# Macaron block: expert feed-forward, state-space mixer, second expert feed-forward

A Trainium2 kernel in raw Bass, and a series of changes to it. Each change is traced through the code, then its result is given.

The kernel holds 32 tiles of 128 tokens in `X` and handles them in eight blocks of four tiles, first through `fa`, then through the mixer, then through `fb`. Each engine runs its own program, on TensorE, ScalarE, VectorE and GpSimd with the first and last block unrolled and the six between in a `Fori` loop, and only semaphore counts order one engine against another. In the mixer, TensorE fills two PSUM banks through the `ring` slots and uses `decp`, `pxp`, `hp`, `yp` and `op` for decays, transposed inputs, state, output and projection. ScalarE empties the ring, together with VectorE for `T0` and `T1`, and applies the activations, VectorE does the scans, the convolution taps and the update of `X`, and GpSimd builds half of each matrix and the root-mean-square factor `yr`. A tile ends with `pe_out`, `dve_mean_square`, `pool_rms` and `dve_final`, which pass it along by `mx["op"]`, `mx["yv"]`, `mx["yr"]` and `mx["fin"]`.

## The inputs

The reference program's inputs, by name, type and shape:

~~~text
L0_attn_hidden_states: float32 [16, 256, 256]
L0_attn_W_in: float32 [256, 1064]
L0_attn_conv_w: float32 [544, 4]
L0_attn_conv_b: float32 [544]
L0_attn_A_log: float32 [8]
L0_attn_D_skip: float32 [8]
L0_attn_dt_bias: float32 [8]
L0_attn_norm_w: float32 [512]
L0_attn_W_out: float32 [512, 256]
L0_ffn_Wg: float32 [2, 256]
L0_ffn_W0a: float32 [512, 256]
L0_ffn_b0a: float32 [512]
L0_ffn_W0b: float32 [256, 512]
L0_ffn_b0b: float32 [256]
L0_ffn_W1a: float32 [512, 256]
L0_ffn_b1a: float32 [512]
L0_ffn_W1b: float32 [256, 512]
L0_ffn_b1b: float32 [256]
~~~

## The kernel

This version passes the check below. Parts that the changes do not touch are left out, as marked.

~~~python
from contextlib import ExitStack
import concourse.bass as bass
from concourse import mybir
F32 = mybir.dt.float32
F32R = mybir.dt.float32r
ALU = mybir.AluOpType
ACT = mybir.ActivationFunctionType
P = 128
BATCH, SEQ, D = 16, 256, 256
TOKENS = BATCH * SEQ
BLOCK = 512
NBLK = TOKENS // BLOCK
TPB = BLOCK // P
SPB = BLOCK // SEQ
NTILE = TOKENS // P
KD = D // P
FF = 512
NEXP = 2
HT = NEXP * FF // P
DI = 512
NQ = DI // P
NH, HD = 8, 64
NS = 16
TAPS = 4
EPS = 1e-5
W_X, W_G, W_BC, W_DT, W_COLS = 0, DI, 2 * DI, 2 * DI + P, 2 * DI + P + NH
C_ROW = 32
# ... lines 28 to 31 left out
K_ID, K_TRI, K_SUF, K_MASK, K_NF, K_END = 0, 4 * P, 5 * P, 6 * P, 10 * P, 10 * P + 1
A_LOW, A_HIGH = 60.0, 28.7
FAST = 200.0
def macaron(nc, x, wa, wb, win, wout, params, consts, bout, out):
    ctx = ExitStack()
    with ctx:
        def sb(name, cols, dt=F32):
            return ctx.enter_context(nc.sbuf_tensor(name, [P, cols], dt))
        def sem(name):
            return ctx.enter_context(nc.semaphore(name))
        X = sb("X", NTILE * D)[:, :].rearrange("p (n d) -> p n d", d=D)
# ... lines 43 to 88 left out
        DEC = sb("DEC", 4 * NTILE * NH)
# ... lines 90 to 93 left out
        M0 = sb("M0", NH * P)
        yg0 = sb("yg0", BLOCK)
        bsel = yg0[:, 0:D]
        sq0 = sb("sq0", BLOCK)
        scores = sb("scores", BLOCK)
        bt = sb("bt", BLOCK)
        part = bt[:, :].rearrange("p (n d) -> p n d", d=D)
        ct = sb("ct", BLOCK)
        bct = sb("bct", TPB * NS)
        bw = stage[:, (3 * NQ + 2) * BLOCK:(3 * NQ + 2) * BLOCK + SPB * P]
        cp = sb("cp", SPB * P)
        cpt = sb("cpt", SPB * P)
# ... lines 106 to 108 left out
        eA = sb("eA", 4 * NH)
        with nc.sbuf_tensor("hid_hi", [P, HT * BLOCK], F32R) as hh, nc.sbuf_tensor("hid_lo", [P, HT * BLOCK], F32R) as hl:
            hid_hi = hh[:, :].rearrange("p (k n) -> p k n", k=HT)
            hid_lo = hl[:, :].rearrange("p (k n) -> p k n", k=HT)
        gated_hi, gated_lo = sb("gated_hi", 2 * BLOCK, F32R), sb("gated_lo", 2 * BLOCK, F32R)
        y_hi, y_lo = ([g[:, n * BLOCK:(n + 1) * BLOCK] for n in range(2)] for g in (gated_hi, gated_lo))
        xt_last = tuple(g[:, :].rearrange("p (k n) -> p k n", k=KD) for g in (gated_hi, gated_lo))
        M = [M0, sb("M1", NH * P)]
        yg = [yg0, sb("yg1", BLOCK)]
        sq = [sq0, sb("sq1", BLOCK)]
        ssq = [sb(f"ssq{n}", P) for n in range(2)]
        conv_space = sb("conv_space", 6 * BLOCK)
        raw = hid + [conv_space[:, n * BLOCK:(n + 1) * BLOCK] for n in range(3)]
        acc = [stage[:, (3 * NQ + n) * BLOCK:(3 * NQ + n + 1) * BLOCK] for n in range(2)] + [
            conv_space[:, n * BLOCK:(n + 1) * BLOCK] for n in range(3, 6)]
        bank = [ctx.enter_context(nc.psum_tensor(f"bank{n}", [P, 512], F32)) for n in range(8)]
        ring, l2p, l1p = bank[0:2], bank[2:4], bank[4:6]
        gatep, dtp = bank[6], bank[7]
        gate_rows, dt_rows = ct[:, :], M0[:, 0:BLOCK]
        decp, pxp, hp, yp, op = bank[2:4], bank[4], bank[5], bank[6], bank[7]
        s_prm, s_cst, s_bo, s_wa, s_wb, s_wi, s_wo, s_out = (
            sem(n) for n in ("params_in", "consts_in", "biases_in", "wa_in", "wb_in", "wi_in", "wo_in", "stored"))
        s_x = [sem(f"x_in{n}") for n in range(NBLK)]
        s_id = sem("identity_in")
        w_scaled, w_hi, w_lo = sem("w_scaled"), sem("w_hi"), sem("w_lo")
        s_const, bias_half = sem("const_set"), sem("bias_half")
        def Phase(name, events):
            return {e: sem(f"{name}_{e}") for e in events}
        norm_events = ("bn", "mv", "stats", "rstd", "xn", "xt", "xhi", "xlo")
        ffn_events = norm_events + (
            "gate_rows", "gate_sb", "gate", "gate_read", "picked", "masks", "l1", "act", "hhi", "hlo", "l2", "xb0", "xb",
            "half", "comb", "dt_rows", "dt_sb", "dt", "dt_read", "mvkept")
        fa = Phase("ffn1", ffn_events)
        fb = Phase("ffn2", ffn_events)
# ... lines 143 to 154 left out
        def pool_rstd(g, f, s, dst):
            g.wait_ge(f["stats"], s + 1)
            g.tensor_tensor(dst, veps[:, :], mhalf[:, :], ALU.pow).then_inc(f["rstd"], 1)
        def dve_apply(v, f, s, blk, mean, rs, first):
            v.wait_ge(f["rstd"], s + 1)
            if not first:
                v.wait_ge(f["xt"], 2 * s)
            for t in range(TPB):
                ins = v.tensor_scalar(xn[:, t, :], X[:, blk * TPB + t, :], mean(t), rs(t),
                                      ALU.subtract, ALU.mult)
            ins.then_inc(f["xn"], 1)
        def pe_turn(pe, f, s, first, banks=ring):
            pe.wait_ge(f["xn"], s + 1)
            for k in range(KD):
                if not first:
                    pe.wait_ge(f["xlo"], 2 * s - 1 + k)
                for t in range(TPB):
                    ins = pe.transpose(banks[k][:, t * P:(t + 1) * P], xn[:, t, k * P:(k + 1) * P], ident)
                ins.then_inc(f["xt"], 1)
        def act_hi(a, f, s, banks=ring, dst=xt_hi):
            for k in range(KD):
                a.wait_ge(f["xt"], 2 * s + k + 1)
                a.activation(dst[:, k, :], banks[k][:, :], ACT.Copy).then_inc(f["xhi"], 1)
        def dve_lo(v, f, s, banks=ring, hi=xt_hi, dst=xt_lo):
            for k in range(KD):
                v.wait_ge(f["xhi"], 2 * s + k + 1)
                v.tensor_tensor(dst[:, k, :], banks[k][:, :], hi[:, k, :].bitcast(F32),
                                ALU.subtract).then_inc(f["xlo"], 1)
        def product(pe, dst, lhs, rhs, ks):
            ks = list(ks)
            for n, k in enumerate(ks):
                pe.matmul(dst, lhs(0, k), rhs(0, k), start=(n == 0), stop=False)
                pe.matmul(dst, lhs(0, k), rhs(1, k), start=False, stop=False)
                ins = pe.matmul(dst, lhs(1, k), rhs(0, k), start=False, stop=(n == len(ks) - 1))
            return ins
        xt = (xt_hi, xt_lo)
        wa2, wb2, wi2, wo2, wg2 = (wa_hi, wa_lo), (wb_hi, wb_lo), (wi_hi, wi_lo), (wo_hi, wo_lo), (wg_hi, wg_lo)
        hid2, y2 = (hid_hi, hid_lo), (y_hi, y_lo)
        def own(dt, i):
            return 2 * i - 1 if dt else i
        def pe_gate(pe, f, i, dt, first):
            s = 0 if first else own(dt, i)
            pe.wait_ge(f["xlo"], 2 * s + 2)
            if not first:
                pe.wait_ge(f["gate_read"], i)
            product(pe, gatep[0:NEXP, :], lambda a, k: wg2[a][:, k, :], lambda a, k: xt[a][:, k, :],
                    range(KD)).then_inc(f["gate_rows"], 1)
        def pe_ffn(pe, f, i, dt, first, last):
            if dt or not first:
                pe_gate(pe, f, i, dt, first)
            for m in range(HT):
                if not (first and m < 2):
                    pe.wait_ge(f["act"], i * HT + m - 1)
                ins = product(pe, l1p[m % 2][:, :], lambda a, k: wa2[a][:, k, m * P:(m + 1) * P],
                              lambda a, k: xt[a][:, k, :], range(KD))
                ins.then_inc(f["l1"], 1)
                if m == 0:
                    pe_columns(pe, f, "gate", i, gatep, gate_rows, NEXP)
            if dt and not first:
                pe_turn(pe, f, 2 * i, False)
            if dt and first:
                pe.wait_ge(w_lo, 4)
            for t in range(TPB):
                if not (first and t < 2):
                    pe.wait_ge(f["comb"], i * TPB + t - 1)
                for e in range(NEXP):
                    if t == 0:
                        pe.wait_ge(f["hlo"], i * HT + 4 * e + 4)
                    ins = product(pe, l2p[t % 2][:, e * D:(e + 1) * D],
                                  lambda a, k: hid2[a][:, k, t * P:(t + 1) * P],
                                  lambda a, k: wb2[a][:, k, :], range(4 * e, 4 * e + 4))
                ins.then_inc(f["l2"], 1)
                if dt and not first and t == 1:
                    pe_columns(pe, f, "dt", i - 1, dtp, dt_rows, NH)
                if t == 0:
                    if dt and not first:
                        pe_dt(pe, f, 2 * i, i - 1)
                    if not last:
                        pe_turn(pe, f, own(dt, i + 1), False)
                    elif dt:
                        pe_turn_mix(pe, 0, True)
        def pe_columns(pe, f, what, b, bank, rows, n):
            pe.wait_ge(f[what + "_sb"], b + 1)
            for t in range(TPB):
                ins = pe.matmul(bank[:, t * n:(t + 1) * n], rows[0:n, t * P:(t + 1) * P], ident[0:n, 0:n],
                                start=True, stop=True)
            ins.then_inc(f[what], 1)
        def pe_dt(pe, f, s, b, xt=xt):
            pe.wait_ge(f["xlo"], 2 * s + 2)
            pe.wait_ge(f["dt_read"], b)
            product(pe, dtp[0:NH, :], lambda a, k: wi2[a][:, k, W_DT:W_DT + NH], lambda a, k: xt[a][:, k, :],
                    range(KD)).then_inc(f["dt_rows"], 1)
        def act_rows(a, f, what, b, bank, rows, n):
            a.wait_ge(f[what + "_rows"], b + 1)
            a.activation(rows[0:n, :], bank[0:n, :], ACT.Copy).then_inc(f[what + "_sb"], 1)
        def act_ffn(a, f, i, dt, first, last):
            act_rows(a, f, "gate", i, gatep, gate_rows, NEXP)
            for m in range(HT):
                n = i * HT + m
                a.wait_ge(f["l1"], n + 1)
                if not (first and m < 2):
                    a.wait_ge(f["hlo"], n - 1)
                func = ACT.Gelu if m < HT // NEXP else ACT.Relu
                a.activation(hid[m % 2], l1p[m % 2][:, :], func, bias=prm[:, Q_B0 + m:Q_B0 + m + 1]).then_inc(f["act"], 1)
                a.wait_ge(f["act"], n + 1)
                a.activation(hid_hi[:, m, :], hid[m % 2], ACT.Copy).then_inc(f["hhi"], 1)
            if dt and not first:
                act_hi(a, f, 2 * i)
                act_rows(a, f, "dt", i - 1, dtp, dt_rows, NH)
            if not last:
                act_hi(a, f, own(dt, i + 1))
        def dve_ffn(v, f, i, dt, first, last):
            v.wait_ge(f["gate"], i + 1)
# ... lines 268 to 275 left out
            def lo(m):
                v.wait_ge(f["hhi"], i * HT + m + 1)
                v.tensor_tensor(hid_lo[:, m, :], hid[m % 2], hid_hi[:, m, :].bitcast(F32),
                                ALU.subtract).then_inc(f["hlo"], 1)
            def combine(t):
                n = i * TPB + t
                v.wait_ge(f["l2"], n + 1)
                v.wait_ge(f["xb"], n + 1)
                v.scalar_tensor_tensor(out=part[:, t % 2, :], in0=l2p[t % 2][:, 0:D], scalar=m0h[:, t:t + 1],
                                       in1=xb[:, t, :], op0=ALU.mult, op1=ALU.add).then_inc(f["half"], 1)
                v.wait_ge(f["half"], n + 1)
                v.scalar_tensor_tensor(out=X[:, i * TPB + t, :], in0=l2p[t % 2][:, D:2 * D], scalar=m1h[:, t:t + 1],
                                       in1=part[:, t % 2, :], op0=ALU.mult, op1=ALU.add).then_inc(f["comb"], 1)
# ... lines 289 to 316 left out
        def dve_stats_own(v, f, s, blk, first=False):
            def there():
                if f is fa:
                    if isinstance(blk, int):
                        v.wait_ge(s_x[blk], 16)
                    else:
                        for n in range(NBLK):
                            v.wait_ge(s_x[n], 16)
                else:
                    v.wait_ge(mx["fin"], (blk + 1) * TPB if isinstance(blk, int) else NTILE)
            dve_stats(v, f, s, blk, mv, there)
        def dve_apply_own(v, f, s, blk, first=False):
            dve_apply(v, f, s, blk, lambda t: mv[:, t, 0:1], lambda t: rstd[:, t:t + 1], first)
        def dve_stats_mixer(v, f, i, s=None):
            b = i - 1
            dve_stats(v, f, 2 * i if s is None else s, b, mvm,
                      lambda: v.wait_ge(f["comb"], i * TPB))
            v.tensor_copy(mv2[:, bass.ds(b * TPB, TPB), :], mvm[:, :, :]).then_inc(f["mvkept"], 1)
        def dve_apply_mixer(v, f, s, b, first=False):
            v.wait_ge(f["mvkept"], b + 1)
            dve_apply(v, f, s, b, lambda t: mv2[:, b * TPB + t, 0:1],
                      lambda t: rstd2[:, bass.ds(b * TPB + t, 1)], first)
        def dve_dt_read(v, f, b):
            v.wait_ge(f["dt"], b + 1)
            v.tensor_copy(dt_raw[:, bass.ds(b * TPB * NH, TPB * NH)], dtp[:, 0:TPB * NH]).then_inc(f["dt_read"], 1)
        def pool_ffn(g, f, i, dt, first, last):
            if dt and not first:
# ... lines 344 to 357 left out
        def blocks(eng, step):
            step(0, True, False)
            with eng.Fori(1, NBLK - 1) as i:
                step(i, False, False)
            step(NBLK - 1, False, True)
# ... lines 363 to 367 left out
        SLOTS = ["T0", "T1", "BC", "x0", "x1", "x2", "x3", "S", "BCT", "g0", "g1", "CPT", "g2", "g3"]
        CONVS = ["BC", "x0", "x1", "x2", "x3"]
        PER = len(SLOTS) // 2
        def slot(i, what):
            j = SLOTS.index(what)
            return j % 2, i * PER + j // 2
        def fill(pe, sl, first=False):
            b, n = sl
            if not first:
                pe.wait_ge(free[b], n)
            return ring[b], full[b]
        def filled(eng, sl):
            b, n = sl
            eng.wait_ge(full[b], n + 1)
            return ring[b], free[b]
        def emptied(eng, sl):
            b, n = sl
            eng.wait_ge(free[b], n + 1)
        def pe_inproj(pe, sl, col, first=False):
            dst, done = fill(pe, sl, first)
            product(pe, dst[:, :], lambda a, k: wi2[a][:, k, col:col + P],
                    lambda a, k: xt[a][:, k, :], range(KD)).then_inc(done, 1)
        def pe_turn_mix(pe, i, first):
            pe.wait_ge(mx["xn"], i + 1)
            for k in range(KD):
                dst, done = fill(pe, slot(i, f"T{k}"), first)
                for t in range(TPB):
                    ins = pe.transpose(dst[:, t * P:(t + 1) * P], xn[:, t, k * P:(k + 1) * P], ident)
                ins.then_inc(done, 1)
        def pe_conv_in(pe, i, n):
            if n == 0:
                for k in range(KD):
                    emptied(pe, slot(i, f"T{k}"))
            pe_inproj(pe, slot(i, CONVS[n]), W_X + (n - 1) * P if n else W_BC)
        def pe_decay(pe, i, c, first):
            for half in range(2):
                if c == 0 and half == 0:
                    pe.wait_ge(mx["dec"], i + 1)
                if not (first and c == 0):
                    pe.wait_ge(mx["scan"], (i * TPB + c) * 2 + half - 1)
                for h in range(4):
                    ins = pe.transpose(decp[half][:, h * P:(h + 1) * P],
                                       dec_b[:, 0, c, 4 * half + h:4 * half + h + 1].broadcast_to([P, P]), ident)
                ins.then_inc(mx["decp"], 1)
        def pe_px(pe, i, c, first):
            if c == 0:
                pe.wait_ge(mx["silu"], (i + 1) * NQ)
            if not (first and c == 0):
                pe.wait_ge(mx["xdt"], i * TPB + c)
            for q in range(NQ):
                ins = pe.transpose(pxp[:, q * P:(q + 1) * P], xs[:, q, c * P:(c + 1) * P], ident)
            ins.then_inc(mx["px"], 1)
        def pe_state(pe, i, s, first):
            c = 2 * s
            pe.wait_ge(mx["xdt"], i * TPB + c + 1)
            if s == 0:
                pe.wait_ge(mx["bwcp"], i + 1)
            if not (first and s == 0):
                pe.wait_ge(mx["hst"], i * SPB + s)
            pe.matmul(hp[:, :], bw[:, s * P:(s + 1) * P], xdt[c % 2], start=True, stop=True).then_inc(mx["hp"], 1)
        def pe_y(pe, i, c, first):
# ... lines 429 to 434 left out
            if c % 2:
                pe.wait_ge(mx["hst"], i * SPB + c // 2 + 1)
                emptied(pe, slot(i, "CPT"))
            for q in range(NQ):
                if c % 2:
                    pe.matmul(yp[:, q * P:(q + 1) * P], hst[:, q * P:(q + 1) * P],
# ... lines 441 to 447 left out
        def pe_out(pe, n, b, first=False):
            if not first:
                pe.wait_ge(mx["fin"], n)
            pe.wait_ge(mx["ssq"], n + 1)
            pe.matmul(op[:, D:D + 1], ssq[b][:, :], ones[:, :], start=True, stop=True)
            pe.wait_ge(mx["ylo"], n + 1)
            product(pe, op[:, 0:D], lambda a, k: y2[a][b][:, k * P:(k + 1) * P],
                    lambda a, k: wo2[a][:, k, :], range(NQ)).then_inc(mx["op"], 1)
        def pe_mix(pe, i, first, last):
            n0 = i * TPB
            dst, done = fill(pe, slot(i, "S"))
            dst_t, done_t = fill(pe, slot(i, "BCT"))
            pe.wait_ge(mx["bcsilu"], i + 1)
            for c in range(TPB):
                ins = pe.matmul(dst[:, c * P:(c + 1) * P], bt[0:NS, c * P:(c + 1) * P], ct[0:NS, c * P:(c + 1) * P],
                                start=True, stop=True)
            ins.then_inc(done, 1)
            for c in range(TPB):
                src = ct if c % 2 else bt
                ins = pe.transpose(dst_t[:, c * NS:(c + 1) * NS], src[0:NS, c * P:(c + 1) * P], ident[0:NS, 0:NS])
            ins.then_inc(done_t, 1)
            pe_px(pe, i, 0, first)
            if not first:
                pe_decay(pe, i, 0, first)
            for q in range(2):
                pe_inproj(pe, slot(i, f"g{q}"), W_G + q * P)
            if first:
                pe_tail(pe)
                pe_decay(pe, i, 0, first)
            dst, done = fill(pe, slot(i, "CPT"))
            pe.wait_ge(mx["bwcp"], i + 1)
            for s in range(SPB):
                ins = pe.transpose(dst[:, s * P:(s + 1) * P], cp[:, s * P:(s + 1) * P], ident)
            ins.then_inc(done, 1)
            for c in range(TPB):
                if c % 2 == 0:
                    pe_state(pe, i, c // 2, first)
                if c + 1 < TPB:
                    pe_px(pe, i, c + 1, first)
                    pe_decay(pe, i, c + 1, first)
                if c == 0:
                    for q in range(2, NQ):
                        pe_inproj(pe, slot(i, f"g{q}"), W_G + q * P)
                    if not last:
                        pe_turn_mix(pe, i + 1, False)
                elif c < 3 and not last:
                    pe_conv_in(pe, i + 1, 2 * c - 1)
                pe_y(pe, i, c, first)
                if 0 < c < 3 and not last:
                    pe_conv_in(pe, i + 1, 2 * c)
                if not (first and c == 0):
                    pe_out(pe, n0 + c - 1, (c - 1) % 2, first and c == 1)
                if c == 0 and not last:
                    pe_conv_in(pe, i + 1, 0)
                if c == 1 and last:
                    emptied(pe, slot(i, "g2"))
                    emptied(pe, slot(i, "g3"))
                    pe_turn(pe, fb, 0, True)
            if last:
                pe.wait_ge(mx["ysum"], NTILE)
                pe_gate(pe, fb, 0, False, True)
                pe_out(pe, n0 + TPB - 1, 1)
        def conv_rows(n):
            return slice(0, C_ROW + NS) if n == 0 else slice(0, P)
        def tap_count(i, n, back):
            return i * 5 * 3 + (n // 2 * 6 + (back - 1) * 2 + n % 2 + 1 if n < 4 else 12 + back)
        def act_raw(a, i, n, first):
            src, done = filled(a, slot(i, CONVS[n]))
            r = conv_rows(n)
            if not first:
                if n == 0:
                    a.wait_ge(mx["bcsilu"], i)
                else:
                    a.wait_ge(mx["silu"], (i - 1) * NQ + n)
            cw = Q_CW + n * TAPS
            a.activation(raw[n][r, :], src[r, :], ACT.Copy)
            a.activation(acc[n][r, :], src[r, :], ACT.Identity, bias=prm[r, Q_CB + n:Q_CB + n + 1],
                         scale=prm[r, cw + 3:cw + 4]).then_inc(done, 1)
        def dve_tap(v, i, n, back):
            if back == 1:
                emptied(v, slot(i, CONVS[n]))
            else:
                v.wait_ge(mx["tap"], tap_count(i, n, back - 1))
            r = conv_rows(n)
            rows = raw[n][r, :].rearrange("p (s t) -> p s t", s=SPB)
            accs = acc[n][r, :].rearrange("p (s t) -> p s t", s=SPB)
            w = Q_CW + n * TAPS + 3 - back
            v.scalar_tensor_tensor(out=accs[:, :, back:], in0=rows[:, :, 0:SEQ - back], scalar=prm[r, w:w + 1],
                                   in1=accs[:, :, back:], op0=ALU.mult, op1=ALU.add).then_inc(mx["tap"], 1)
        def act_silu_bc(a, i, first):
            a.wait_ge(mx["tap"], tap_count(i, 0, 3))
            if not first:
                b, n = slot(i - 1, "BCT")
                a.wait_ge(full[b], n + 1)
            a.activation(bt[0:NS, :], acc[0][0:NS, :], ACT.Silu)
            a.activation(ct[0:NS, :], acc[0][C_ROW:C_ROW + NS, :], ACT.Silu).then_inc(mx["bcsilu"], 1)
        def act_silu_x(a, i, q, first):
            a.wait_ge(mx["tap"], tap_count(i, 1 + q, 3))
            if not first:
                if q == 0:
                    a.wait_ge(mx["px"], i * TPB)
                a.wait_ge(mx["xd"], (i - 1) * NQ + q + 1)
            a.activation(xs[:, q, :], acc[1 + q], ACT.Silu).then_inc(mx["silu"], 1)
        def act_xd(a, i, q, first):
            if not first and q == 0:
                a.wait_ge(mx["ysum"], i * TPB)
            a.wait_ge(mx["silu"], i * NQ + q + 1)
            a.activation(xd[:, q, :], xs[:, q, :], ACT.Copy, scale=prm[:, Q_DS + q:Q_DS + q + 1]).then_inc(mx["xd"], 1)
        def act_gate(a, i, q, first):
            src, done = filled(a, slot(i, f"g{q}"))
            if not first and q == 0:
                a.wait_ge(mx["yg"], i * TPB)
            a.activation(gs[:, q, :], src[:, :], ACT.Silu).then_inc(done, 1)
        def act_copy(a, i, what, dst, cols, wait):
            src, done = filled(a, slot(i, what))
            wait()
            a.activation(dst, src[:, 0:cols], ACT.Copy).then_inc(done, 1)
        def act_out(a, i, c, first):
            n = i * TPB + c
            if not (first and c < 2):
                a.wait_ge(mx["ssq"], n - 1)
            a.wait_ge(mx["yg"], n + 1)
            a.activation(sq[c % 2][:, :], yg[c % 2][:, :], ACT.Square).then_inc(mx["sq"], 1)
            if not (first and c < 2):
                a.wait_ge(mx["op"], n - 1)
            a.activation(y_hi[c % 2], yg[c % 2][:, :], ACT.Copy).then_inc(mx["yhi"], 1)
        def act_xt_hi(a, i, first):
            for k in range(KD):
                src, _ = filled(a, slot(i, f"T{k}"))
                if k == 0 and not first:
                    b, n = slot(i - 1, "g3")
                    a.wait_ge(full[b], n + 1)
                a.activation(xt_hi[:, k, :], src[:, :], ACT.Copy).then_inc(mx["xhi"], 1)
        def dve_xt_lo(v, i):
            for k in range(KD):
                v.wait_ge(mx["xhi"], 2 * i + k + 1)
                b, _ = slot(i, f"T{k}")
                v.tensor_tensor(xt_lo[:, k, :], ring[b][:, :], xt_hi[:, k, :].bitcast(F32),
                                ALU.subtract).then_inc(free[b], 1)
        def act_ahead(a, i, c, first):
            if c == 0:
                act_xt_hi(a, i, first)
                act_raw(a, i, 0, first)
            elif c == 1:
                act_raw(a, i, 1, first)
                act_raw(a, i, 2, first)
            elif c == 2:
                act_silu_bc(a, i, first)
                act_raw(a, i, 3, first)
                act_raw(a, i, 4, first)
            else:
                for q in range(NQ):
                    act_silu_x(a, i, q, first)
        def act_mix(a, i, first, last):
            def scores_free():
                if not first:
                    for half in range(2):
                        a.wait_ge(mm[half], i * TPB)
            act_copy(a, i, "S", scores[:, :], BLOCK, scores_free)
            def bct_free():
                if not first:
                    a.wait_ge(mx["bwcp"], i)
            act_copy(a, i, "BCT", bct[:, :], TPB * NS, bct_free)
            act_gate(a, i, 0, first)
            act_gate(a, i, 1, first)
            if first:
                act_tail(a)
            def cpt_free():
                if not first:
                    a.wait_ge(mx["yp"], i * TPB)
            act_copy(a, i, "CPT", cpt[:, :], SPB * P, cpt_free)
            for q in range(NQ):
                act_xd(a, i, q, first)
            act_gate(a, i, 2, first)
            act_gate(a, i, 3, first)
            for c in range(TPB):
                if c % 2 == 0 and not last:
                    act_ahead(a, i + 1, c, False)
                act_out(a, i, c, first)
                if c % 2 and not last:
                    act_ahead(a, i + 1, c, False)
                if c == 1 and last:
                    act_hi(a, fb, 0)
        def dve_scan_half(v, i, c, half, first):
            n = (i * TPB + c) * 2 + half
            v.wait_ge(mx["decp"], n + 1)
            if not (first and c == 0):
                v.wait_ge(mm[half], i * TPB + c)
            v.tensor_tensor_scan(decay[half][:, :], decp[half][:, :], ident4, 0.0,
                                 ALU.mult, ALU.add).then_inc(mx["scan"], 1)
        def matrix(eng, i, c, half, first):
            n = i * TPB + c
            if c == 0:
                emptied(eng, slot(i, "S"))
            if not (first and c < 2):
                eng.wait_ge(mx["yp"], n - 1)
            eng.wait_ge(mx["scan"], 2 * n + half + 1)
            eng.tensor_tensor(M[c % 2][:, half * 4 * P:(half + 1) * 4 * P].rearrange("p (h t) -> p h t", h=4),
                              decay[half][:, :].rearrange("p (h t) -> p h t", h=4),
                              scores[:, c * P:(c + 1) * P].unsqueeze(1).broadcast_to([P, 4, P]),
                              ALU.mult).then_inc(mm[half], 1)
        def dve_xdt(v, i, c, first):
            n = i * TPB + c
            v.wait_ge(mx["px"], n + 1)
            if not (first and c < 2):
                v.wait_ge(mx["yp"], n - 1)
            v.tensor_tensor(xdt[c % 2].rearrange("p (h d) -> p h d", h=NH),
                            pxp[:, :].rearrange("p (h d) -> p h d", h=NH),
                            dec_b[:, 1, c, :].unsqueeze(2).broadcast_to([P, NH, HD]), ALU.mult).then_inc(mx["xdt"], 1)
        def dve_scaled_bc(v, i, first):
            emptied(v, slot(i, "BCT"))
            if not first:
                v.wait_ge(mx["hp"], i * SPB)
            for s in range(SPB):
                for dst, c, kind in ((bw, 2 * s, 3), (cp, 2 * s + 1, 2)):
                    ins = v.tensor_tensor(dst[:, s * P:(s + 1) * P].rearrange("p (h n) -> p h n", h=NH),
                                          bct[:, c * NS:(c + 1) * NS].unsqueeze(1).broadcast_to([P, NH, NS]),
                                          dec_b[:, kind, c, :].unsqueeze(2).broadcast_to([P, NH, NS]), ALU.mult)
            ins.then_inc(mx["bwcp"], 1)
        def dve_state(v, i, s, first):
            v.wait_ge(mx["hp"], i * SPB + s + 1)
            if not (first and s == 0):
                v.wait_ge(mx["yp"], i * TPB + 2 * s)
            v.tensor_tensor(hst[:, :], hp[:, :], cst[:, K_MASK:K_MASK + DI], ALU.mult).then_inc(mx["hst"], 1)
        def dve_y(v, i, c, first):
            n = i * TPB + c
            if c == 0:
                v.wait_ge(mx["xd"], (i + 1) * NQ)
            if not (first and c < 2):
                v.wait_ge(mx["sq"], n - 1)
# ... lines 678 to 680 left out
            here = slice(c * P, (c + 1) * P)
            y4 = yg[c % 2][:, :].rearrange("p (q t) -> p q t", q=NQ)
            v.tensor_tensor(y4, yp[:, :].rearrange("p (q t) -> p q t", q=NQ), xd[:, :, here],
                            ALU.add).then_inc(mx["ysum"], 1)
            v.wait_ge(mx["ysum"], n + 1)
# ... lines 686 to 688 left out
        def dve_mean_square(v, n, first=False):
            if not first:
                v.wait_ge(mx["yr"], n)
            v.wait_ge(mx["op"], n + 1)
            v.tensor_scalar(yv[:, :], op[:, D:D + 1], 1.0 / DI, EPS, ALU.mult, ALU.add).then_inc(mx["yv"], 1)
        def dve_final(v, n):
            v.wait_ge(mx["yr"], n + 1)
            v.scalar_tensor_tensor(out=X[:, n, :], in0=op[:, 0:D], scalar=yr[:, :], in1=X[:, n, :],
                                   op0=ALU.mult, op1=ALU.add).then_inc(mx["fin"], 1)
        def pool_rms(g, n, first=False):
            if not first:
                g.wait_ge(mx["fin"], n)
            g.wait_ge(mx["yv"], n + 1)
            g.tensor_tensor(yr[:, :], yv[:, :], mhalf[:, 0:1], ALU.pow).then_inc(mx["yr"], 1)
        def pool_out(g, i, c, first):
            n, b = i * TPB + c, c % 2
            g.wait_ge(mx["sq"], n + 1)
            g.tensor_tensor(sq[b][:, 0:2 * P], sq[b][:, 0:2 * P], sq[b][:, 2 * P:4 * P], ALU.add).then_inc(mx["ssq0"], 1)
            if not (first and c < 2):
                g.wait_ge(mx["op"], n - 1)
            g.wait_ge(mx["yhi"], n + 1)
            g.tensor_tensor(y_lo[b], yg[b][:, :], y_hi[b].bitcast(F32), ALU.subtract).then_inc(mx["ylo"], 1)
            g.wait_ge(mx["ssq0"], n + 1)
            g.tensor_tensor(ssq[b][:, :], sq[b][:, 0:P], sq[b][:, P:2 * P], ALU.add).then_inc(mx["ssq"], 1)
        def pool_mix(g, i, first, last):
            n0 = i * TPB
            matrix(g, i, 0, 1, first)
            if last:
                pool_rstd(g, fb, 0, rstd[:, :])
            for c in range(TPB):
                if c + 1 < TPB:
                    matrix(g, i, c + 1, 1, first)
                if c == 0 and not first:
                    pool_rms(g, n0 - 1)
                pool_out(g, i, c, first)
                if c:
                    pool_rms(g, n0 + c - 1, first and c == 1)
            if last:
                pool_rms(g, n0 + 3)
        def dve_dec(v, i, first):
            if not first:
                v.wait_ge(mx["bwcp"], i)
                v.wait_ge(mx["decp"], i * TPB * 2)
            v.tensor_copy(dec[:, :].rearrange("p (k n) -> p k n", k=4),
                          dec4[:, :, bass.ds(i * TPB * NH, TPB * NH)]).then_inc(mx["dec"], 1)
            v.wait_ge(mx["dec"], i + 1)
        def dve_mix_xn(v, i, first):
            if not first:
                filled(v, slot(i - 1, "T1"))
            for t in range(TPB):
                ins = v.tensor_scalar(xn[:, t, :], X[:, i * TPB + t, :], mv2[:, i * TPB + t, 0:1],
                                      rstd2[:, bass.ds(i * TPB + t, 1)], ALU.subtract, ALU.mult)
            ins.then_inc(mx["xn"], 1)
        def dve_mix(v, i, first, last):
            n0 = i * TPB
            dve_dec(v, i, first)
            dve_scan_half(v, i, 0, 0, first)
            dve_scan_half(v, i, 0, 1, first)
            dve_scaled_bc(v, i, first)
            dve_xdt(v, i, 0, first)
            matrix(v, i, 0, 0, first)
            if not last:
                dve_mix_xn(v, i + 1, False)
            else:
                dve_stats_own(v, fb, 0, 0)
            for c in range(TPB):
                if c + 1 < TPB:
                    dve_xdt(v, i, c + 1, first)
                    dve_scan_half(v, i, c + 1, 0, first)
                    dve_scan_half(v, i, c + 1, 1, first)
                if c == 1 and not first:
                    dve_final(v, n0 - 1)
                if c % 2 == 0:
                    dve_state(v, i, c // 2, first)
                if c + 1 < TPB:
                    matrix(v, i, c + 1, 0, first)
                if c == 0 and not last:
                    dve_xt_lo(v, i + 1)
                dve_y(v, i, c, first)
                if c == 0 and not first:
                    dve_mean_square(v, n0 - 1)
                if c:
                    tiles = ((0, 1), (2, 3), (4,))[c - 1]
                    for back in range(1, TAPS):
                        if not last:
                            for tile in tiles:
                                dve_tap(v, i + 1, tile, back)
                        if back == 1:
                            dve_mean_square(v, n0 + c - 1, first and c == 1)
                        elif back == 2:
                            dve_final(v, n0 + c - 1)
                if c == 0 and last:
                    filled(v, slot(i, "T1"))
                    dve_apply_own(v, fb, 0, 0, True)
                if c == 2 and last:
                    dve_lo(v, fb, 0)
            if last:
                dve_mean_square(v, n0 + 3)
                dve_final(v, n0 + 3)
        tail = Phase("dt", ("v", "av", "e", "u", "ln", "um1", "z", "den", "rec", "q", "q2", "ez", "dt0", "dt",
                            "clip", "eA", "a1", "a2", "a3", "a", "dA", "cum", "P", "done"))
        NA = NTILE * NH
        tmp = [stage[:, 2 * NQ * BLOCK + n * NA:2 * NQ * BLOCK + (n + 1) * NA] for n in range(8)]
        t_v, t_a, t_e, t_u, t_l, t_z, t_r, t_q = tmp
        dt_all, dA_all = dec4[:, 1, :], dec4[:, 0, :]
        def per_head(col):
            return eA[:, col * NH:(col + 1) * NH].unsqueeze(1).broadcast_to([P, NTILE, NH])
        def by_head(ap):
            return ap.rearrange("p (n h) -> p n h", h=NH)
        def dve_tail(v):
            def step(ins, s):
                ins.then_inc(s, 1)
                v.wait_ge(s, 1)
# ... lines 802 to 842 left out
        def pe_tail(pe):
            pe.wait_ge(tail["a"], 1)
            pe.matmul(yp[:, 0:NA], cst[:, K_TRI:K_TRI + P], t_a, start=True, stop=True)
            pe.matmul(yp[:, NA:2 * NA], cst[:, K_SUF:K_SUF + P], t_a, start=True, stop=True).then_inc(tail["cum"], 1)
# ... lines 847 to 870 left out
        def _(g):
# ... lines 872 to 880 left out
            g.wait_ge(s_prm, 16)
            for q in range(NQ):
                ins = g.tensor_scalar(st_wo[:, q * D:(q + 1) * D], st_wo[:, q * D:(q + 1) * D],
                                      prm[:, Q_NW + q:Q_NW + q + 1], None, ALU.mult)
            ins.then_inc(w_scaled, 1)
            g.wait_ge(bias_half, 2)
            blocks(g, lambda i, first, last: pool_ffn(g, fa, i, True, first, last))
            pool_rstd(g, fa, 2 * NBLK - 1, rstd2[:, (NBLK - 1) * TPB:NTILE])
            blocks(g, lambda i, first, last: pool_mix(g, i, first, last))
            blocks(g, lambda i, first, last: pool_ffn(g, fb, i, False, first, last))
        @block.scalar
        def _(a):
            a.wait_ge(s_prm, 16)
            a.activation(wg_hi.rearrange("p k n -> p (k n)"), prm[:, Q_WG:Q_WG + KD * 2], ACT.Copy).then_inc(w_hi, 1)
            for k in range(KD):
                a.wait_ge(s_wa, 32)
                a.activation(wa_hi[:, k, :], st_wa[:, k * HT * P:(k + 1) * HT * P], ACT.Copy).then_inc(w_hi, 1)
                a.wait_ge(fa["xt"], k + 1)
                a.activation(xt_hi[:, k, :], ring[k][:, :], ACT.Copy).then_inc(fa["xhi"], 1)
            def hi(dst, src):
                a.activation(dst.rearrange("p k n -> p (k n)"), src, ACT.Copy).then_inc(w_hi, 1)
# ... lines 902 to 908 left out
            with a.Fori(1, NBLK - 1) as i:
                act_ffn(a, fa, i, True, False, False)
            act_ffn(a, fa, NBLK - 1, True, False, True)
            act_xt_hi(a, 0, True)
            act_raw(a, 0, 0, True)
            act_raw(a, 0, 1, True)
            act_raw(a, 0, 2, True)
            act_raw(a, 0, 3, True)
            act_hi(a, fa, 2 * NBLK - 1, l1p, xt_last[0])
            act_rows(a, fa, "dt", NBLK - 1, dtp, dt_rows, NH)
            act_raw(a, 0, 4, True)
            act_silu_bc(a, 0, True)
            for q in range(NQ):
                act_silu_x(a, 0, q, True)
            blocks(a, lambda i, first, last: act_mix(a, i, first, last))
            blocks(a, lambda i, first, last: act_ffn(a, fb, i, False, first, last))
        @block.vector
        def _(v):
            dve_stats_own(v, fa, 0, 0)
            v.wait_ge(s_prm, 16)
            v.wait_ge(w_hi, 1)
            v.tensor_tensor(wg_lo.rearrange("p k n -> p (k n)"), prm[:, Q_WG:Q_WG + KD * 2],
                            wg_hi.rearrange("p k n -> p (k n)").bitcast(F32), ALU.subtract).then_inc(w_lo, 1)
            dve_apply_own(v, fa, 0, 0, True)
            for k in range(KD):
                v.wait_ge(w_hi, k + 2)
                v.tensor_tensor(wa_lo[:, k, :], st_wa[:, k * HT * P:(k + 1) * HT * P], wa_hi[:, k, :].bitcast(F32),
                                ALU.subtract).then_inc(w_lo, 1)
                v.wait_ge(fa["xhi"], k + 1)
                v.tensor_tensor(xt_lo[:, k, :], ring[k][:, :], xt_hi[:, k, :].bitcast(F32),
                                ALU.subtract).then_inc(fa["xlo"], 1)
            def lo(dst, hi, src, n):
                v.wait_ge(w_hi, n)
                v.tensor_tensor(dst.rearrange("p k n -> p (k n)"), src,
                                hi.rearrange("p k n -> p (k n)").bitcast(F32), ALU.subtract).then_inc(w_lo, 1)
# ... lines 944 to 950 left out
            dve_stats_mixer(v, fa, NBLK, 2 * NBLK - 1)
            for back in range(1, TAPS):
                dve_tap(v, 0, 0, back)
                dve_tap(v, 0, 1, back)
            filled(v, slot(0, "T1"))
            dve_apply_mixer(v, fa, 2 * NBLK - 1, NBLK - 1)
# ... lines 957 to 990 left out
def kernel(**inputs):
# ... lines 992 to 996 left out
    def tiles(w, k):
        return np.ascontiguousarray(w.reshape(k, P, -1).transpose(1, 0, 2).reshape(P, -1))
    def rows(v):
        return np.broadcast_to(v.reshape(1, -1), (P, v.size))
# ... lines 1001 to 1026 left out
    cst[:, K_ID:K_ID + 4 * P] = np.tile(np.eye(P, dtype=f), (1, 4))
# ... lines 1028 to 1034 left out
    args = [nc.dram_tensor(f"in_{n}", v.shape, F32, kind="ExternalInput").ap() for n, v in arrays.items()]
    out = nc.dram_tensor("out_0", (TOKENS, D), F32, kind="ExternalOutput").ap()
# ... lines 1037 to 1040 left out
~~~

## The check

Each version is built for the chip and then run in the instruction-level simulator with its race detector on. The run must end, and the outputs must be finite and agree with the reference within bounds. A version can fail by a data race (a PSUM bank conflict among them), a semaphore race, a deadlock, NaN or inf, wrong values, a read of memory that it has not written, or a refusal by the build. The simulator fills memory that was never written with NaN and refuses most reads of bytes that still belong to an earlier tile.

## Change 1, to the kernel above

~~~diff
--- before.py
+++ after.py
@@ -704,6 +704,8 @@
             n, b = i * TPB + c, c % 2
             g.wait_ge(mx["sq"], n + 1)
             g.tensor_tensor(sq[b][:, 0:2 * P], sq[b][:, 0:2 * P], sq[b][:, 2 * P:4 * P], ALU.add).then_inc(mx["ssq0"], 1)
+            if c:
+                pool_rms(g, n - 1, first and c == 1)
             if not (first and c < 2):
                 g.wait_ge(mx["op"], n - 1)
             g.wait_ge(mx["yhi"], n + 1)
@@ -721,8 +723,6 @@
                 if c == 0 and not first:
                     pool_rms(g, n0 - 1)
                 pool_out(g, i, c, first)
-                if c:
-                    pool_rms(g, n0 + c - 1, first and c == 1)
             if last:
                 pool_rms(g, n0 + 3)
         def dve_dec(v, i, first):
@@ -744,6 +744,8 @@
             dve_dec(v, i, first)
             dve_scan_half(v, i, 0, 0, first)
             dve_scan_half(v, i, 0, 1, first)
+            if not first:
+                dve_final(v, n0 - 2)
             dve_scaled_bc(v, i, first)
             dve_xdt(v, i, 0, first)
             matrix(v, i, 0, 0, first)
@@ -773,9 +775,9 @@
                         if not last:
                             for tile in tiles:
                                 dve_tap(v, i + 1, tile, back)
-                        if back == 1:
+                        if back == (1 if c < 3 else 2):
                             dve_mean_square(v, n0 + c - 1, first and c == 1)
-                        elif back == 2:
+                        elif back == 2 and (c < 3 or last):
                             dve_final(v, n0 + c - 1)
                 if c == 0 and last:
                     filled(v, slot(i, "T1"))
~~~

The change calls `pool_rms` inside `pool_out`, gives `dve_mean_square` a later tap round at `c == 3`, and, outside the last block, leaves that step's `dve_final` to the next block's `dve_mix`. Two things are to be checked: whether `dve_final` is reached exactly once for every tile, the last block's `n0 + 2` included, and whether `pool_rms` gets its `mx["yv"]` count without needing later work of `pool_out`.

In `dve_mix` both calls stand in one `if`/`elif`, with `back` running over 1, 2, 3. Blocks 0 to 6 leave tile `n0 + 2` to the next block's `dve_final(v, n0 - 2)` and `n0 + 3` to its call at `c == 1`. The last block has `n0` 28 and finishes 28 and 29 at `c` 1 and 2. At `c == 3`, `back == 2`, the condition `back == (1 if c < 3 else 2)` is true, so `elif back == 2 and (c < 3 or last)` is not reached. Tile 30 gets no `dve_final`.

The `pool_rms` place holds: the count of `mx["yv"]` for tile `n - 1` comes through `pe_out` of that tile, which needs no `pool_out` later than that of tile `n - 1`.

So `mx["fin"]` stands at 30. VectorE's closing `dve_mean_square(v, n0 + 3)` waits for `mx["op"]` at 32. That increment is `pe_out` of tile 31, which waits for `mx["fin"]` at 31. The only increment left is `dve_final(v, n0 + 3)`, behind the waiting `dve_mean_square`. The circle is closed.

Verdict: it deadlocks.

Result: the version deadlocked.

~~~text
DeadlockException: Deadlock detected!
simulate(): machine quiescent with 21 timeline(s) still parked — deadlock:
  core 0 I-1113: parked on SemWait { wait: SyncWait { sync_type: semaphore, id: 164, ant_name: Some("ffn2_l1"), wait_mode: sem_ge_imm, wait_value: Some(1), wait_reg: None }, receive_overhead_ns: 8 }
  core 0 I-1115: parked on DeviceAcquire { device: Engine { engine: Activation, component: WAIT_STAGE }, role: OTHER, parts: DeviceParts { mask: 65535, mode: 0 } }
  core 0 I-1117: parked on DeviceAcquire { device: Engine { engine: Activation, component: WAIT_STAGE }, role: OTHER, parts: DeviceParts { mask: 65535, mode: 0 } }
  core 0 I-1119: parked on DeviceAcquire { device: Engine { engine: Activation, component: WAIT_STAGE }, role: OTHER, parts: DeviceParts { mask: 65535, mode: 0 } }
[cut]
~~~

## Change 2, to the kernel above

This one passes the check and is taken as given; a later change starts from it.

~~~diff
--- before.py
+++ after.py
@@ -466,11 +466,11 @@
                 src = ct if c % 2 else bt
                 ins = pe.transpose(dst_t[:, c * NS:(c + 1) * NS], src[0:NS, c * P:(c + 1) * P], ident[0:NS, 0:NS])
             ins.then_inc(done_t, 1)
-            pe_px(pe, i, 0, first)
             if not first:
                 pe_decay(pe, i, 0, first)
             for q in range(2):
                 pe_inproj(pe, slot(i, f"g{q}"), W_G + q * P)
+            pe_px(pe, i, 0, first)
             if first:
                 pe_tail(pe)
                 pe_decay(pe, i, 0, first)
@@ -588,15 +588,12 @@
             if c == 0:
                 act_xt_hi(a, i, first)
                 act_raw(a, i, 0, first)
-            elif c == 1:
-                act_raw(a, i, 1, first)
-                act_raw(a, i, 2, first)
-            elif c == 2:
-                act_silu_bc(a, i, first)
-                act_raw(a, i, 3, first)
-                act_raw(a, i, 4, first)
+            elif c < 3:
+                act_raw(a, i, 2 * c, first)
+                if c == 2:
+                    act_silu_bc(a, i, first)
             else:
-                for q in range(NQ):
+                for q in range(NQ - 1):
                     act_silu_x(a, i, q, first)
         def act_mix(a, i, first, last):
             def scores_free():
@@ -608,6 +605,7 @@
                 if not first:
                     a.wait_ge(mx["bwcp"], i)
             act_copy(a, i, "BCT", bct[:, :], TPB * NS, bct_free)
+            act_silu_x(a, i, NQ - 1, first)
             act_gate(a, i, 0, first)
             act_gate(a, i, 1, first)
             if first:
@@ -621,10 +619,12 @@
             act_gate(a, i, 2, first)
             act_gate(a, i, 3, first)
             for c in range(TPB):
-                if c % 2 == 0 and not last:
+                if c == 0 and not last:
                     act_ahead(a, i + 1, c, False)
+                elif c < 3 and not last:
+                    act_raw(a, i + 1, 2 * c - 1, False)
                 act_out(a, i, c, first)
-                if c % 2 and not last:
+                if c and not last:
                     act_ahead(a, i + 1, c, False)
                 if c == 1 and last:
                     act_hi(a, fb, 0)
@@ -704,6 +704,8 @@
             n, b = i * TPB + c, c % 2
             g.wait_ge(mx["sq"], n + 1)
             g.tensor_tensor(sq[b][:, 0:2 * P], sq[b][:, 0:2 * P], sq[b][:, 2 * P:4 * P], ALU.add).then_inc(mx["ssq0"], 1)
+            if c:
+                pool_rms(g, n - 1, first and c == 1)
             if not (first and c < 2):
                 g.wait_ge(mx["op"], n - 1)
             g.wait_ge(mx["yhi"], n + 1)
@@ -721,8 +723,6 @@
                 if c == 0 and not first:
                     pool_rms(g, n0 - 1)
                 pool_out(g, i, c, first)
-                if c:
-                    pool_rms(g, n0 + c - 1, first and c == 1)
             if last:
                 pool_rms(g, n0 + 3)
         def dve_dec(v, i, first):
@@ -744,6 +744,8 @@
             dve_dec(v, i, first)
             dve_scan_half(v, i, 0, 0, first)
             dve_scan_half(v, i, 0, 1, first)
+            if not first:
+                dve_final(v, n0 - 2)
             dve_scaled_bc(v, i, first)
             dve_xdt(v, i, 0, first)
             matrix(v, i, 0, 0, first)
@@ -773,9 +775,9 @@
                         if not last:
                             for tile in tiles:
                                 dve_tap(v, i + 1, tile, back)
-                        if back == 1:
+                        if back == (1 if c < 3 else 2):
                             dve_mean_square(v, n0 + c - 1, first and c == 1)
-                        elif back == 2:
+                        elif back == (2 if c < 3 else 3) and (c < 3 or last):
                             dve_final(v, n0 + c - 1)
                 if c == 0 and last:
                     filled(v, slot(i, "T1"))
@@ -918,7 +920,7 @@
             act_rows(a, fa, "dt", NBLK - 1, dtp, dt_rows, NH)
             act_raw(a, 0, 4, True)
             act_silu_bc(a, 0, True)
-            for q in range(NQ):
+            for q in range(NQ - 1):
                 act_silu_x(a, 0, q, True)
             blocks(a, lambda i, first, last: act_mix(a, i, first, last))
             blocks(a, lambda i, first, last: act_ffn(a, fb, i, False, first, last))
~~~

## Change 3, on top of change 2

~~~diff
--- before.py
+++ after.py
@@ -466,6 +466,7 @@
                 src = ct if c % 2 else bt
                 ins = pe.transpose(dst_t[:, c * NS:(c + 1) * NS], src[0:NS, c * P:(c + 1) * P], ident[0:NS, 0:NS])
             ins.then_inc(done_t, 1)
+            pe_px(pe, i, 0, first)
             if not first:
                 pe_decay(pe, i, 0, first)
             for q in range(2):
~~~

The change adds a `pe_px(pe, i, 0, first)` call in `pe_mix` after the `BCT` transposes, ahead of the decay and gate products. Two things are to be checked: whether every write of `pxp` is ordered against `dve_xdt`'s read of that bank, and whether `mx["px"]` rises by one per chunk, as the waits in `dve_xdt` and `act_silu_x` count it.

`pxp` is bank 4, and `pe_px(pe, 0, 0, True)` now stands both ahead of and behind the gate products. In block 0 `dve_xdt` of chunk 0 follows both scan halves, which need the `pe_decay` that TensorE issues after the second `pe_px`. Matmuls complete in program order, as the Trainium skill's TensorE page states, so this read follows both writes.

Each call raises `mx["px"]`, so chunk 0 leaves it at 2. `dve_xdt` of chunk 1 waits for `n + 1`, which is 2 and was to mean `pe_px` of chunk 1; `first and c < 2` skips its `mx["yp"]` wait. `pe_px` of chunk 1 waits only for `mx["xdt"]` at 1, the post of chunk 0.

Once chunk 0's `dve_xdt` is done, both are free: VectorE reads `pxp` for chunk 1 while TensorE transposes chunk 1 into it. Nothing orders the two accesses of bank 4, and a read that came first would take chunk 0's values. The `act_silu_x` wait for 4 is also met one chunk early, but that concerns chunk 3, later in the block.

Verdict: it fails with a data race.

Result: the version failed with a data race.

~~~text
PsumBankConflict: PSUM bank conflict (core 0): PE WRITE(bank4) and the earlier DVE READ(bank4) both use PSUM bank 4, partitions 0-31, and nothing orders them: the earlier instruction is DVE instruction #493 and engine PE is only synchronized with DVE instructions through #487. Two engines may not access one 2048-byte PSUM bank within the same 32-partition quadrant at the same time, reads included and whether or not their bytes overlap (here partitions 0-127 on DVE and 0-127 on PE): the bank is one single-ported RAM per partition and the hardware does not arbitrate. On trn2 the NEFF runs to completion and NRT reports TRAINIUM_NC_ERROR_TYPE_PSUM_COLLISION (NRT_EXEC_COMPLETED_WITH_ERR, code 1004), a colliding read can return corrupted data and a colliding Activation or DVE write is mostly dropped; measured for every pairing of a PE write, an Activation read or write and a DVE read or write in one block, clean across quadrants and across banks. Order the two with a semaphore wait, or put them on different banks. (neuron-cc's scheduler fences such pairs, in a pass concourse does not run; Tile serializes the accesses to each PSUM bank.)
[cut]
~~~

## Change 4, to the kernel above

~~~diff
--- before.py
+++ after.py
@@ -704,6 +704,8 @@
             n, b = i * TPB + c, c % 2
             g.wait_ge(mx["sq"], n + 1)
             g.tensor_tensor(sq[b][:, 0:2 * P], sq[b][:, 0:2 * P], sq[b][:, 2 * P:4 * P], ALU.add).then_inc(mx["ssq0"], 1)
+            if c:
+                pool_rms(g, n - 1, first and c == 1)
             if not (first and c < 2):
                 g.wait_ge(mx["op"], n - 1)
             g.wait_ge(mx["yhi"], n + 1)
@@ -721,8 +723,6 @@
                 if c == 0 and not first:
                     pool_rms(g, n0 - 1)
                 pool_out(g, i, c, first)
-                if c:
-                    pool_rms(g, n0 + c - 1, first and c == 1)
             if last:
                 pool_rms(g, n0 + 3)
         def dve_dec(v, i, first):
@@ -744,6 +744,8 @@
             dve_dec(v, i, first)
             dve_scan_half(v, i, 0, 0, first)
             dve_scan_half(v, i, 0, 1, first)
+            if not first:
+                dve_final(v, n0 - 2)
             dve_scaled_bc(v, i, first)
             dve_xdt(v, i, 0, first)
             matrix(v, i, 0, 0, first)
@@ -773,9 +775,9 @@
                         if not last:
                             for tile in tiles:
                                 dve_tap(v, i + 1, tile, back)
-                        if back == 1:
+                        if back == (1 if c < 3 else 2):
                             dve_mean_square(v, n0 + c - 1, first and c == 1)
-                        elif back == 2:
+                        elif back == (2 if c < 3 else 3) and (c < 3 or last):
                             dve_final(v, n0 + c - 1)
                 if c == 0 and last:
                     filled(v, slot(i, "T1"))
~~~

The change calls `pool_rms` inside `pool_out`, moves `dve_mean_square` and `dve_final` one tap round later at `c == 3`, and, outside the last block, leaves that `dve_final` to the next `dve_mix`. Two things are to be checked: whether `pool_rms` gets its `mx["yv"]` and `mx["fin"]` counts without needing later work of `pool_out`, and whether `dve_final` runs once per tile, in order, through the last block.

`pool_rms` for tile `n - 1` now stands in `pool_out` of tile `n`, ahead of its `mx["ylo"]` and `mx["ssq"]`. It waits for `mx["yv"]` at `n`, posted by `dve_mean_square` of tile `n - 1` once `mx["op"]` is `n`. That `pe_out` needs `mx["ssq"]` and `mx["ylo"]` at `n`, which the finished `pool_out` of tile `n - 1` posted. The `mx["fin"]` count of `n - 1` ends with `dve_final` of tile `n - 2`: at `c == 1` it is `dve_final(v, n0 - 1)` early in the step, and at `c` 2 and 3 it is the previous step's `back == 2`. Neither count needs later work of `pool_out`.

Block 0 runs `dve_final` for tiles 0 and 1. Each later block takes `n0 - 2` behind its first scan halves, `n0 - 1` at `c == 1`, then `n0` and `n0 + 1`. In the last block `back == 3` takes tile 30 and the closing call tile 31, so 32 run in order. The scans ahead of the deferred call need `pe_decay`, which TensorE issues before `pe_out` of `n0 - 1` waits for `mx["fin"]` at `n0 - 1`, so no circle forms and `op` is kept.

Verdict: it passes the check.

Result: the version passed the check.
